# A change to a kernel

A Trainium2 kernel in raw Bass for eight cores. Each change is traced through the code before it is run; then its result is given, and at the end why.

## The inputs

From the reference program:

~~~python
kernel_name = 'mk_adj_preln_d2_adj_r2_b9fc50'
~~~

The reference program's inputs, by name, type and shape, before any split over the cores:

~~~text
x: float32 [8, 1024, 128]
adj: float32 [8, 1024, 1024]
L0_gnn_fc_w: float32 [128, 1024]
L0_gnn_fc_b: float32 [1024]
L0_gnn_q_w: float32 [128, 1]
L0_gnn_q_b: float32 [1]
L0_gnn_k_w: float32 [128, 1]
L0_gnn_k_b: float32 [1]
L0_gnn_fp_w: float32 [1024, 128]
L0_gnn_fp_b: float32 [128]
L1_gnn_w_se: float32 [3, 128]
L1_gnn_b_se: float32 [3]
L1_gnn_conv1_w: float32 [128, 128, 1]
L1_gnn_bn1_g: float32 [128]
L1_gnn_bn1_b: float32 [128]
L1_gnn_bn1_m: float32 [128]
L1_gnn_bn1_v: float32 [128]
L1_gnn_conv2_w: float32 [128, 128, 17]
L1_gnn_bn2_g: float32 [128]
L1_gnn_bn2_b: float32 [128]
L1_gnn_bn2_m: float32 [128]
L1_gnn_bn2_v: float32 [128]
L1_gnn_w_msg: float32 [128, 128]
L1_gnn_b_msg: float32 [128]
L1_gnn_w_ih: float32 [384, 256]
L1_gnn_b_ih: float32 [384]
L1_gnn_w_hh: float32 [384, 128]
L1_gnn_b_hh: float32 [384]
~~~

## The kernel

This version passes the check below. Parts that the changes do not touch are left out, as marked.

~~~python
import math
from contextlib import ExitStack
import numpy as np
import concourse.bass as bass
from concourse import mybir
F32 = mybir.dt.float32
F32R = mybir.dt.float32r
ALU = mybir.AluOpType
ACT = mybir.ActivationFunctionType
AX = mybir.AxisListType
CORES = 8
P = 128
N, D, H, S = 1024, 128, 8, 3
T = N // P
HALF = N // 2
W = D + 1
TAPS = 17
PAD = TAPS // 2
EPS = 1e-5
SLOPE = 0.01
HALF_C = math.exp(30.0)
HALF_SPAN = (1.0 - SLOPE) / 2
WARM_UP = 18
RING = 16
R_ROWS = 2
PARTS = ((0, 5), (5, T))
JOBS = [(h, 0, T) for h in range(H - 2)] + [(h, *part) for part in PARTS for h in (H - 2, H - 1)]
JOB_OF_HEAD = [[job[0] for job in JOBS].index(h) for h in range(H)]
JOBS_DONE = (len(JOBS) - 2, len(JOBS))
ROWS_PROD, ROWS_SQ_N, ROWS_SQ_M = (0, 4), (32, 2), (64, 2)
DIST_ROWS = 64 + 2 * S
FEATURES = 96
VEC = {}
_at = 0
for _name, _cols in (("ident", P), ("fcb", H), ("kq_w", 2), ("qk_b", 2), ("bn", 8), ("b_gate", 6), ("b_dist", 2),
                     ("dist_scale", 2), ("minus_lo", 2), ("fp_b", D), ("b_msg", D)):
    VEC[_name] = (_at, _at + _cols)
    _at += _cols
VEC_COLS = _at
VEC_FIRST = VEC["fp_b"][0]
KQ = 2 * H
LATE = {"w_msg": (0, D), "conv1": (D, 2 * D), "w_dist": (2 * D, 2 * D + FEATURES),
        "w_hh": (2 * D + FEATURES, 2 * D + FEATURES + 3 * D)}
LATE_COLS = 2 * D + FEATURES + 3 * D
RAW_COLS = TAPS * D + 6 * D
def build(nc, x, adj_t_in, fc_t_in, fp_in, vecs_in, late_in, raw_in, out, r_dram):
    with ExitStack() as ctx:
        def sb(name, shape, dt=F32):
            return ctx.enter_context(nc.sbuf_tensor(name, shape, dt))
        def sem(name):
            return ctx.enter_context(nc.semaphore(name))
        with nc.sbuf_tensor("ring", [P, RING, N], F32) as ring, nc.sbuf_tensor("adj_t", [P, T, N], F32) as adj_t, \
                nc.sbuf_tensor("x_in", [P, T, D], F32) as x_in, nc.sbuf_tensor("h0", [P, T, D], F32) as h0:
# ... lines 54 to 56 left out
        kern_hi_tiles = sb("kern_hi_tiles", [P, T, N], F32R)
        msg_lo = sb("msg_lo", [P, T, D], F32R)
        msg_hi = sb("msg_hi", [P, T, D], F32R)
        h0_t = sb("h0_t", [P, N])
        y = sb("y", [P, T, D])
        with nc.sbuf_tensor("values2", [P, T, W], F32) as values2, nc.sbuf_tensor("values3", [P, T, W], F32) as values3:
            pass
        dist_l, dist_r = sb("dist_l", [P, T * W], F32R)[:, 0:N], sb("dist_r", [P, T * W], F32R)[:, 0:N]
        values = [sb(f"values{i}", [P, T, W]) for i in range(2)] + [values2, values3]
        r_row = [sb(f"r_row{i}", [P, N]) for i in range(R_ROWS)]
        kq_sb = sb("kq_sb", [P, T, 2 * H])
        k_low = sb("k_low", [P, T, H])
# ... lines 69 to 77 left out
        w_kq, w_val = w_all[:, 0:KQ], w_all[:, KQ:].rearrange("p (h d) -> p h d", h=2)
# ... lines 79 to 85 left out
        vecs = sb("vecs", [P, VEC_COLS])
# ... lines 87 to 91 left out
        b_gate = sb("b_gate", [P, 3])
        with nc.sbuf_tensor("fc_t", [P, H, D], F32) as fc_t, nc.sbuf_tensor("fp", [P, H, D], F32) as fp:
            pass
        conv2_hi = sb("conv2_hi", [P, TAPS, D], F32R)
        conv2_lo = sb("conv2_lo", [P, TAPS, D], F32R)
        w_ih_hi = sb("w_ih_hi", [P, 2, 3 * D], F32R)
        w_ih_lo = sb("w_ih_lo", [P, 2, 3 * D], F32R)
        conv_hi = sb("conv_hi", [P, N + 2 * PAD], F32R)
        conv_lo = sb("conv_lo", [P, N + 2 * PAD], F32R)
        nmp_hi, nmp_lo = dist_l, dist_r
        x_conv_hi = sb("x_conv_hi", [P, N], F32R)
        x_conv_lo = sb("x_conv_lo", [P, N], F32R)
        h0_hi, h0_lo = conv_hi[:, PAD:PAD + N], conv_lo[:, PAD:PAD + N]
        w_val_hi, w_val_lo = x_conv_hi[:, 0:(H - 2) * D], x_conv_lo[:, 0:(H - 2) * D]
# ... lines 106 to 108 left out
        h1_t = layer1[:, 2, :]
# ... lines 110 to 115 left out
        conv_raw, h1_biased, x1_t = ring[:, 9, :], ring[:, 10, :], ring[:, 11, :]
        dist_raw = [ring[:, 12, :], ring[:, 13, :]]
        x_conv = ring[:, 14, :]
        r_gate, gh_half, z_gate = ring[:, 12, :], ring[:, 13, :], ring[:, 15, :]
        step, kept = ring[:, 0, :], ring[:, 1, :]
        out_t = ring[:, 2, :]
        ln = []
# ... lines 123 to 129 left out
        ln_shift = sb("ln_shift", [P, T])
        def vec(name):
            return vecs[:, VEC[name][0]:VEC[name][1]]
        ident, bn = vec("ident"), vec("bn").rearrange("p (l v) -> p l v", l=2)
        b_gate_in = vec("b_gate").rearrange("p (s g) -> p s g", s=2)
        b_dist, dist_scale, minus_lo = vec("b_dist"), vec("dist_scale"), vec("minus_lo")
        w_msg, conv1_w, w_dist, w_hh = (late[:, a:b] for a, b in (LATE["w_msg"], LATE["conv1"], LATE["w_dist"],
                                                                 LATE["w_hh"]))
        banks = ctx.enter_context(nc.psum_tensor("banks", [P, 8, HALF], F32))
        def bank_pair(i):
            return banks[:, i:i + 2, :].rearrange("p c n -> p (c n)")
        o_ps = [banks[:, 0:3, :], banks[:, 3:6, :]]
        slot_b = bank_pair(6)
        q0_ps = bank_pair(1)
        w_kq_ps, bias_ps = banks[:, 5, 3 * P:3 * P + KQ], banks[:, 4, 0:H]
        kq_cols = w_kq_ps.rearrange("p (i h) -> p h i", i=2)
        w_first_ps = banks[:, 0, 0:2 * D]
        kt_ps, km_ps = banks[0:H, 0, 2 * P:3 * P], banks[:, 0, 3 * P:3 * P + H]
        kqv_ps = banks[:, 3:6, 0:3 * (KQ + D)].rearrange("p b (k c) -> p b k c", k=3)
# ... lines 149 to 152 left out
        conv2_ps = [banks[:, 3, :], banks[:, 0, :]]
        dist_ps = [bank_pair(1), bank_pair(4)]
        x1_turn_ps, nmp_ps = bank_pair(6), bank_pair(6)
        gate_h_ps, gate_r_ps, gate_z_ps = bank_pair(1), bank_pair(4), bank_pair(6)
        gate_n_ps = [banks[:, 0, :], banks[:, 3, :]]
        def first_values(t):
            return kqv_ps[:, t // 3, t % 3, KQ:]
        def o_block(j, i):
            return o_ps[j % 2][:, i // 3, (i % 3) * W:(i % 3 + 1) * W]
# ... lines 162 to 165 left out
        late_loaded, raw_loaded = sem("late_loaded"), sem("raw_loaded")
# ... lines 167 to 169 left out
        w_product, bout_product = sem("w_product"), sem("bout_product")
        kq_product, bias_product = sem("kq_product"), sem("bias_product")
        w_val_ready, w_kq_ready = sem("w_val_ready"), sem("w_kq_ready")
# ... lines 173 to 188 left out
        h0_hi_ready, h0_split = sem("h0_hi_ready"), sem("h0_split")
        w_val_hi_ready, w_val_split = sem("w_val_hi_ready"), sem("w_val_split")
# ... lines 191 to 193 left out
        h1_turned, h1_t_ready = sem("h1_turned"), sem("h1_t_ready")
# ... lines 195 to 203 left out
        nmp_product, nmp_hi_ready, nmp_ready = sem("nmp_product"), sem("nmp_hi_ready"), sem("nmp_ready")
        conv2_product, conv2_added = sem("conv2_product"), sem("conv2_added")
        x_conv_hi_ready, x_conv_ready = sem("x_conv_hi_ready"), sem("x_conv_ready")
        gate_h_product, gate_r_product = sem("gate_h_product"), sem("gate_r_product")
        gate_z_product, gate_n_product = sem("gate_z_product"), sem("gate_n_product")
        gh_ready, r_ready, rgh_ready = sem("gh_ready"), sem("r_ready"), sem("rgh_ready")
        z_tanh_ready, kept_half_ready, kept_ready = sem("z_tanh_ready"), sem("kept_half_ready"), sem("kept_ready")
        n_added, n_ready, step_ready = sem("n_added"), sem("n_ready"), sem("step_ready")
        step_scaled, out_ready = sem("step_scaled"), sem("out_ready")
        out_stored = [sem(f"out_stored{i}") for i in range(2)]
        def block(buf, t):
            return buf[:, t * P:(t + 1) * P]
        def half(buf, i):
            return buf[:, i * HALF:(i + 1) * HALF]
        def tile_slot(j, t):
            return (T * j + t) % RING
        def token_columns(part):
            return slice(PARTS[part][0] * P, PARTS[part][1] * P)
        def pieces(part):
            a, b = PARTS[part][0] * P, PARTS[part][1] * P
            cuts = [a] + [c for c in (HALF,) if a < c < b] + [b]
            return [slice(c, d) for c, d in zip(cuts, cuts[1:])]
        LN_PARTS = (((0, 4), (4, T)), PARTS)
        LATE_TAPS = 4
        def values_done(h, t):
            if h < 2:
                return T * h + t + 1
            return T * 2 * (h // 2) + T * (t // (T // 2)) + 2 * (t % (T // 2)) + h % 2 + 1
        blk = ctx.enter_context(nc.Block())
        def load_x(eng, part):
            span = slice(*LN_PARTS[0][part])
            eng.dma_start(x_in[:, span, :], x[:, span, :]).then_inc(x_loaded[part], 16)
        @blk.sync
        def _(sp):
            load_x(sp, 0)
            sp.dma_start(vecs[:, 0:VEC_FIRST], vecs_in[:, 0:VEC_FIRST]).then_inc(vecs_loaded[0], 16)
            sp.dma_start(fc_t.rearrange("p h i -> p (h i)"), fc_t_in).then_inc(fc_loaded, 16)
            sp.dma_start(fp.rearrange("p h d -> p (h d)"), fp_in).then_inc(fp_loaded, 16)
            sp.dma_start(vecs[:, VEC_FIRST:], vecs_in[:, VEC_FIRST:]).then_inc(vecs_loaded[1], 16)
            for i in range(T // 2):
                sp.dma_start(adj_t[:, 2 * i:2 * i + 2, :], adj_t_in[:, 2 * i:2 * i + 2, :]).then_inc(adj_loaded[i], 16)
            sp.wait_ge(r_stored, 16)
            for h in range(1, H):
                if h >= R_ROWS:
                    sp.wait_ge(tile_filled, T * (JOB_OF_HEAD[h - R_ROWS] + 1))
                sp.dma_start(r_row[h % R_ROWS][:, :], r_dram[h:h + 1, :].to_broadcast([P, N]))\
                  .then_inc(r_loaded[h % R_ROWS], 16)
                if h == R_ROWS - 1:
                    sp.dma_start(raw, raw_in).then_inc(raw_loaded, 16)
                    sp.dma_start(late[:, :], late_in).then_inc(late_loaded, 16)
            for i in range(2):
                sp.wait_ge(out_ready, i + 1)
                sp.dma_start(half(out, i), half(out_t, i)).then_inc(out_stored[i], 16)
            for i in range(2):
                sp.wait_ge(out_stored[i], 16)
        @blk.gpsimd
        def _(pool):
            pool.memset(ones[:, :], 1.0).then_inc(consts_ready, 1)
            pool.memset(minus_half[:, :], -0.5).then_inc(consts_ready, 1)
            def rstd(layer, part):
                s, span = ln[layer], slice(*LN_PARTS[layer][part])
                pool.wait_ge(s["s_mv"], part + 1)
                pool.tensor_scalar(s["var"][:, span], s["mv"][:, span, 1], EPS, None, ALU.add).then_inc(s["s_var"], 1)
                pool.wait_ge(s["s_var"], part + 1)
                pool.tensor_tensor(s["rstd"][:, span], s["var"][:, span], minus_half[:, span], ALU.pow)\
                    .then_inc(s["s_rstd"], 1)
            pool.wait_ge(consts_ready, 2)
            rstd(0, 0)
            rstd(0, 1)
            pool.wait_ge(w_kq_ready, 1)
            pool.tensor_scalar(wq_rep[:, :], ones[:, :], w_kq[:, H:H + 1], None, ALU.mult).then_inc(wq_rep_ready, 1)
            pool.wait_ge(vecs_loaded[0], 16)
            pool.tensor_scalar(bn_tmp[:, :, 0], bn[:, :, 3], EPS, None, ALU.add).then_inc(bn_step, 1)
            pool.wait_ge(bn_step, 1)
            pool.tensor_tensor(bn_tmp[:, :, 1], bn_tmp[:, :, 0], minus_half[:, 0:2], ALU.pow).then_inc(bn_step, 1)
            rstd(1, 0)
            rstd(1, 1)
        @blk.tensor
        def _(pe):
            pe.wait_ge(consts_ready, 1)
            for _ in range(WARM_UP):
                pe.matmul(block(slot_b, 0), ones[:, :], ones[:, :], start=True, stop=True)
            def turn_h0(part):
                pe.wait_ge(ln[0]["s_out"], part + 1)
                pe.wait_ge(h0_act_ready, part + 1)
                for t in range(*LN_PARTS[0][part]):
                    last = pe.transpose(block(slot_b, t), h0[:, t, :], ident)
                last.then_inc(h0_turned, 1)
            def score_bias():
                pe.wait_ge(kq_sum_rep_ready, 1)
                pe.matmul(bias_ps, kq_sum_rep[:, :], vec("fcb"), start=True, stop=True).then_inc(bias_product, 1)
            def first_value_weights():
                pe.wait_ge(fp_loaded, 16)
                for h in range(2):
                    last = pe.matmul(block(w_first_ps, h), fc_t[:, h, :], fp[:, h, :], start=True, stop=True)
                last.then_inc(w_product, 1)
            def other_value_weights():
                pe.wait_ge(values_ready, 2 * T)
                for h in range(2, H):
                    last = pe.matmul(block(w_rest_ps, h - 2), fc_t[:, h, :], fp[:, h, :], start=True, stop=True)
                last.then_inc(w_product, 1)
            def scores_and_values(t):
                last = pe.matmul(kqv_ps[:, t // 3, t % 3, :], block(h0_t, t), w_all[:, 0:KQ + D], start=True, stop=True)
                if t in (5, T - 1):
                    last.then_inc(k_scored, 1)
            def head_values(h):
                for t in range(T):
                    last = pe.matmul(block(slot_b, t), block(h0_t, t), w_val[:, h, :], start=True, stop=True)
                    if t % (T // 2) == T // 2 - 1:
                        last.then_inc(z_ready, 1)
            def pair_values(k):
                pe.wait_ge(values_ready, T * (k + 2))
                pe.wait_ge(h0_split, 1)
                pe.wait_ge(w_val_split, 1)
                cols = slice(k // 2 * 2 * D, (k // 2 + 1) * 2 * D)
                for i in range(T // 2):
                    t = k % 2 * (T // 2) + i
                    slot = slot_b[:, i * 2 * D:(i + 1) * 2 * D]
                    pe.matmul(slot, block(h0_hi, t), w_val_hi[:, cols], start=True, stop=False)
                    pe.matmul(slot, block(h0_hi, t), w_val_lo[:, cols], start=False, stop=False)
                    last = pe.matmul(slot, block(h0_lo, t), w_val_hi[:, cols], start=False, stop=True)
                last.then_inc(z_ready, 1)
            def spread_q0(i):
                cols = slice(i * N // 4, (i + 1) * N // 4)
                pe.matmul(q0_ps[:, cols], wq_rep[:, :], h0_t[:, cols], start=True, stop=True).then_inc(q0_product, 1)
            pe.wait_ge(vecs_loaded[0], 16)
            pe.wait_ge(fc_loaded, 16)
            for h in range(H):
                last = pe.matmul(kq_cols[:, h, :], fc_t[:, h, :], vec("kq_w"), start=True, stop=True)
            last.then_inc(kq_product, 1)
            turn_h0(0)
            score_bias()
            first_value_weights()
            turn_h0(1)
            pe.wait_ge(w_kq_ready, 1)
            pe.wait_ge(w_val_ready, 1)
            pe.wait_ge(b_sum_ready, 1)
# ... lines 341 to 346 left out
            pe.wait_ge(k_part_ready, 1)
            pe.transpose(kt_ps, k_part[:, :], ident).then_inc(k_part_turned, 1)
            spread_q0(1)
            pe.wait_ge(k_diag_ready, 1)
            pe.matmul(km_ps, ones[0:H, :], k_diag[:, :], start=True, stop=True).then_inc(k_max_spread, 1)
            spread_q0(2)
            spread_q0(3)
            head_values(1)
            def turn_query_rows():
                pe.wait_ge(r_col_ready, 1)
                pe.wait_ge(values_ready, T)
                pe.matmul(rt_ps, r_col[:, :, :].rearrange("p h t -> p (h t)"), ident, start=True, stop=True)\
                  .then_inc(r_turned, 1)
            def output_bias():
                pe.wait_ge(fp_acc_ready, H)
                pe.wait_ge(vecs_loaded[1], 16)
                pe.wait_ge(values_ready, T * 5)
                pe.matmul(bout_ps, ones[:, :], fp_acc[:, :], start=True, stop=False)
                pe.matmul(bout_ps, ident, vec("fp_b"), start=False, stop=True).then_inc(bout_product, 1)
            def turn_h1(part):
                pe.wait_ge(ln[1]["s_out"], part + 1)
                if part == 0:
                    pe.wait_ge(values_ready, T * H)
                a, b = PARTS[part]
                for t in range(a, b):
                    last = pe.transpose(block(h1_turn_ps[part], t - a), h1[:, t, :], ident)
                last.then_inc(h1_turned, 1)
# ... lines 374 to 398 left out
            def project(ps, w, part, rows, done):
                for cols in pieces(part):
                    last = pe.matmul(ps[0:rows, cols], w, h1_t[:, cols], start=True, stop=True)
                last.then_inc(done, 1)
            def messages(part):
                for t in range(*PARTS[part]):
                    last = pe.matmul(block(msg_ps, t), block(h1_t, t), w_msg, start=True, stop=True)
                last.then_inc(msg_product, 1)
# ... lines 407 to 435 left out
            def turn_x1():
                pe.wait_ge(msg_added, 2)
                for t in range(T):
                    last = pe.transpose(block(x1_turn_ps, t), x1[:, t, :], ident)
                last.then_inc(x1_turned, 1)
            def distances(m):
                if m == 0:
                    pe.wait_ge(dist_ready, 1)
                    pe.wait_ge(s_read, 2)
                elif m == 1:
                    pe.wait_ge(conv_hi_ready, 2)
                else:
                    pe.wait_ge(kern_ready, m - 1)
                for i in range(2):
                    last = pe.matmul(half(dist_ps[m % 2], i), block(dist_l, m)[0:DIST_ROWS, :],
                                     half(dist_r, i)[0:DIST_ROWS, :], start=True, stop=True)
                last.then_inc(dist_product, 1)
            def pass_messages(m):
                if m == 0:
                    pe.wait_ge(msg_split, 1)
                    pe.wait_ge(x1_t_ready, 1)
                pe.wait_ge(kern_split, m + 1)
                terms = ((msg_hi, kern_hi), (msg_lo, kern_hi), (msg_hi, kern_lo))
                for i in range(2):
                    for n, (sent, tiles) in enumerate(terms):
                        last = pe.matmul(half(nmp_ps, i), sent[:, m, :], half(tiles[m], i), start=(m == 0 and n == 0),
                                         stop=(m == T - 1 and n == len(terms) - 1), skip_group_check=True)
                if m == T - 1:
                    last.then_inc(nmp_product, 1)
            def from_in(g, i):
                hi, lo = ((x_conv_hi, x_conv_lo), (nmp_hi, nmp_lo))[i]
                w_hi, w_lo = w_ih_hi[:, i, g * D:(g + 1) * D], w_ih_lo[:, i, g * D:(g + 1) * D]
                return [(w_hi, hi), (w_hi, lo), (w_lo, hi)]
            def gate(slots, early, late_terms, done, by_halves=False):
                for first, group in ((True, early), (False, late_terms)):
                    if not first and group:
                        pe.wait_ge(nmp_ready, 2)
                    for i in range(2):
                        for n, (w, v) in enumerate(group):
                            ends = n == len(group) - 1 and (not first or not late_terms)
                            last = pe.matmul(slots[i], w, half(v, i), start=(first and n == 0), stop=ends,
                                             skip_group_check=True)
                        if group is (late_terms or early) and (by_halves or i == 1):
                            last.then_inc(done, 1)
            def hidden(g):
                return [(w_hh[:, g * D:(g + 1) * D], h1_t)]
            def halves(slot):
                return [half(slot, 0), half(slot, 1)]
            pe.wait_ge(late_loaded, 16)
            project_part(0)
            pe.wait_ge(conv_filled, 1)
# ... lines 487 to 493 left out
            for m in range(T):
                pass_messages(m)
            pe.wait_ge(kern_ready, T)
            gate(halves(gate_h_ps), hidden(2), [], gate_h_product)
            pe.wait_ge(x_conv_ready, 2)
            gate(halves(gate_r_ps), hidden(0) + from_in(0, 0), from_in(0, 1), gate_r_product, by_halves=True)
            gate(gate_n_ps, from_in(2, 0), from_in(2, 1), gate_n_product, by_halves=True)
            gate(halves(gate_z_ps), hidden(1) + from_in(1, 0), from_in(1, 1), gate_z_product, by_halves=True)
        @blk.scalar
        def _(act):
            def copy(dst, src):
                return act.activation(dst, src, ACT.Copy)
            load_x(act, 1)
# ... lines 507 to 510 left out
                                          scale=ln[0]["rstd"][:, t:t + 1])
                last.then_inc(h0_act_ready, 1)
            act.wait_ge(kq_product, 1)
            copy(w_kq, w_kq_ps).then_inc(w_kq_ready, 1)
            act.wait_ge(h0_turned, 1)
            act.activation(half(h0_t, 0), half(slot_b, 0), ACT.Relu).then_inc(h0_t_ready[0], 1)
            act.wait_ge(w_product, 1)
            copy(w_val[:, 0:2, :].rearrange("p h d -> p (h d)"), w_first_ps).then_inc(w_val_ready, 1)
            act.wait_ge(q0_ready, 1)
            act.activation(half(r_row[0], 0), half(r_row[0], 0), ACT.Exp, scale=-HALF_SPAN).then_inc(r0_half_ready, 1)
            act.wait_ge(k_low_ready, 1)
            act.activation(p_col[:, :, :], k_low[:, :, :], ACT.Exp, scale=HALF_SPAN).then_inc(p_half_ready, 1)
            act.wait_ge(q0_ready, 2)
            act.activation(half(r_row[0], 1), half(r_row[0], 1), ACT.Exp, scale=-HALF_SPAN).then_inc(r0_half_ready, 1)
            act.wait_ge(p_half_ready, 1)
            act.activation(p_col[:, :, :], p_col[:, :, :], ACT.Square, scale=HALF_C)
            act.activation(v_col[:, :, :], k_low[:, :, :], ACT.Exp, scale=SLOPE).then_inc(pv_ready, 1)
            act.wait_ge(pv_ready, 1)
            def scale_values(h):
                for t in range(T):
                    if h > 0 and t % (T // 2) == 0:
                        act.wait_ge(z_ready, 2 * (h - 1) + t // (T // 2) + 1)
                    if t == 0:
                        copy(values[h][:, :, D:W], v_col[:, :, h:h + 1])
                    act.activation(values[h][:, t, 0:D], first_values(t) if h == 0 else block(slot_b, t), ACT.Copy,
                                   scale=v_col[:, t, h:h + 1]).then_inc(values_ready, 1)
            def scale_pair(k):
                act.wait_ge(z_ready, 2 + k + 1)
                heads = (k // 2 * 2 + 2, k // 2 * 2 + 3)
                if k % 2 == 0:
                    for h in heads:
                        copy(values[h % 4][:, :, D:W], v_col[:, :, h:h + 1])
                for i in range(T // 2):
                    t = k % 2 * (T // 2) + i
                    for h in heads:
                        act.activation(values[h % 4][:, t, 0:D], slot_b[:, (2 * i + h % 2) * D:(2 * i + h % 2 + 1) * D],
                                       ACT.Copy, scale=v_col[:, t, h:h + 1]).then_inc(values_ready, 1)
            def query_rows():
                act.wait_ge(q_ready, 1)
                act.activation(r_col[:, :, :], r_col[:, :, :], ACT.Exp, scale=-HALF_SPAN).then_inc(r_half_ready, 1)
                act.wait_ge(r_half_ready, 1)
                act.activation(r_col[:, :, :], r_col[:, :, :], ACT.Square, scale=HALF_C).then_inc(r_col_ready, 1)
            def store_query_rows():
                act.wait_ge(r_turned, 1)
                copy(r_turned_sb[:, :], rt_ps).then_inc(r_turned_read, 1)
                act.wait_ge(r_turned_read, 1)
                act.dma_start(r_dram.rearrange("h (t n) -> (h t) n", t=T), r_turned_sb[:, :]).then_inc(r_stored, 16)
# ... lines 558 to 560 left out
            scale_values(1)
            copy(h0_hi, h0_t[:, :]).then_inc(h0_hi_ready, 1)
            for k in range(-1, H - 2):
                if k >= 0:
                    scale_pair(k)
                else:
                    act.wait_ge(w_product, 2)
                    copy(w_val_hi, w_rest_ps).then_inc(w_val_hi_ready, 1)
                    act.wait_ge(ln[0]["s_out"], 2)
                    act.wait_ge(h0_act_ready, 2)
                    act.activation(y[:, :, :], h0[:, :, :], ACT.Relu).then_inc(y_ready, 1)
                if k == 2:
                    act.wait_ge(bout_product, 1)
                    copy(b_out[:, :], bout_ps).then_inc(b_out_ready, 1)
                    act.wait_ge(raw_loaded, 16)
                    copy(conv2_hi[:, :, :].rearrange("p k o -> p (k o)"), taps_raw).then_inc(split_hi_ready, 1)
                elif k == 3:
                    copy(w_ih_hi[:, :, :].rearrange("p i n -> p (i n)"), ih_raw).then_inc(split_hi_ready, 1)
            def tanh_y(part):
                act.wait_ge(head_added, JOBS_DONE[part])
                span = slice(*PARTS[part])
                act.activation(y_tanh[:, span, :], y[:, span, :], ACT.Tanh, scale=0.5).then_inc(y_tanh_ready, 1)
            def copy_h1_t(part):
                act.wait_ge(h1_turned, part + 1)
                act.activation(h1_t[:, token_columns(part)], h1_turn_ps[part], ACT.Relu).then_inc(h1_t_ready, 1)
            def conv_input(part):
                cols = token_columns(part)
                act.wait_ge(conv1_product, part + 1)
                act.activation(conv_hi[:, PAD + cols.start:PAD + cols.stop], conv1_ps[:, cols], ACT.Relu,
                               bias=bn_aff[:, 0, 1:2], scale=bn_aff[:, 0, 0:1]).then_inc(conv_filled, 1)
                act.activation(conv_raw[:, cols], conv1_ps[:, cols], ACT.Relu, bias=bn_aff[:, 0, 1:2],
                               scale=bn_aff[:, 0, 0:1]).then_inc(conv_hi_ready, 1)
            def dist_features(part):
                cols = token_columns(part)
                act.wait_ge(s_product, part + 1)
                for side, (r0, r1), func in ((0, (0, 64), ACT.Identity), (0, (64, DIST_ROWS), ACT.Square),
                                             (1, (0, 32), ACT.Identity), (1, (32, 64), ACT.Square),
                                             (1, (64, DIST_ROWS), ACT.Identity)):
                    scale = dist_scale[r0:r1, side:side + 1] if func == ACT.Identity else 1.0
                    last = act.activation(dist_raw[side][r0:r1, cols], feature_ps[r0:r1, cols], func,
                                          bias=b_dist[r0:r1, side:side + 1], scale=scale)
                last.then_inc(s_read, 1)
# ... lines 603 to 618 left out
            def split_kernel_hi(m):
                act.wait_ge(masked_ready, m + 1)
                copy(kern_hi[m], kern[m]).then_inc(kern_hi_ready, 1)
            def conv_hi_part(i):
                act.wait_ge(conv2_added, i + 1)
                act.activation(half(x_conv_hi, i), half(x_conv, i), ACT.Relu).then_inc(x_conv_hi_ready, 1)
            act.wait_ge(x1_turned, 1)
            copy(x1_t[:, :], x1_turn_ps).then_inc(x1_t_ready, 1)
            for m in range(T):
                act.wait_ge(dist_product, m + 1)
# ... lines 629 to 636 left out
            for i in range(2):
                copy(half(nmp_hi, i), half(nmp_ps, i)).then_inc(nmp_hi_ready, 1)
            act.wait_ge(gate_h_product, 1)
            act.activation(gh_half[:, :], gate_h_ps, ACT.Identity, bias=b_gate[:, 2:3], scale=0.5).then_inc(gh_ready, 1)
            for i in range(2):
                act.wait_ge(gate_r_product, i + 1)
# ... lines 643 to 645 left out
                act.wait_ge(n_added, i + 1)
                act.activation(half(r_gate, i), half(r_gate, i), ACT.Tanh, bias=b_gate_in[:, 0, 2:3])\
                   .then_inc(n_ready, 1)
            for i in range(2):
                act.wait_ge(gate_z_product, i + 1)
                act.activation(half(z_gate, i), half(gate_z_ps, i), ACT.Tanh, bias=b_gate[:, 1:2], scale=0.5)\
                   .then_inc(z_tanh_ready, 1)
        @blk.vector
        def _(dve):
            def moments(layer, src, part):
                s, (a, b) = ln[layer], LN_PARTS[layer][part]
                for t in range(a, b):
                    last = dve.bn_stats(s["stats"][:, t, :], src[:, t, :])
                last.then_inc(s["s_stats"], 1)
                dve.wait_ge(s["s_stats"], part + 1)
                for t in range(a, b):
                    last = dve.bn_aggr(s["mv"][:, t, :], s["stats"][:, t, :])
                last.then_inc(s["s_mv"], 1)
            def normalise(layer, src, dst, part):
                s, (a, b) = ln[layer], LN_PARTS[layer][part]
# ... lines 666 to 681 left out
            dve.tensor_scalar(kq_sum_rep[:, :], ones[:, :], vec("kq_w")[:, 0:1], vec("kq_w")[:, 1:2], ALU.mult, ALU.add)\
               .then_inc(kq_sum_rep_ready, 1)
            dve.tensor_tensor(qk_b_sum[:, :], vec("qk_b")[:, 0:1], vec("qk_b")[:, 1:2], ALU.add)\
# ... lines 685 to 717 left out
            def query_columns():
                dve.tensor_tensor(r_col[:, :, :].rearrange("p h t -> p t h"), kq_sb[:, :, H:KQ],
                                  q_shift[:, None, :].to_broadcast([P, T, H]), ALU.add).then_inc(q_shifted, 1)
                dve.wait_ge(q_shifted, 1)
                dve.tensor_scalar(r_col[:, :, :], r_col[:, :, :], 0.0, None, ALU.max).then_inc(q_ready, 1)
            def sum_output_bias():
                for h in range(H):
                    if h == 0:
                        dve.tensor_scalar(fp_acc[:, :], fp[:, 0, :], vec("fcb")[:, 0:1], None, ALU.mult)\
                           .then_inc(fp_acc_ready, 1)
                        continue
                    dve.wait_ge(fp_acc_ready, h)
                    dve.scalar_tensor_tensor(out=fp_acc[:, :], in0=fp[:, h, :], scalar=vec("fcb")[:, h:h + 1],
                                             in1=fp_acc[:, :], op0=ALU.mult, op1=ALU.add).then_inc(fp_acc_ready, 1)
            def add_output_bias():
                dve.wait_ge(b_out_ready, 1)
                dve.wait_ge(head_added, 5)
                dve.tensor_tensor(y[:, :, :], y[:, :, :], b_out[:, None, :].to_broadcast([P, T, D]), ALU.add)\
                   .then_inc(y_ready, 1)
# ... lines 737 to 792 left out
            def split_lo(n, lo, whole, hi):
                dve.wait_ge(split_hi_ready, n + 1)
                dve.tensor_tensor(lo, whole, hi.bitcast(F32), ALU.subtract).then_inc(split_ready, 1)
            def first_output(part):
                span = slice(*PARTS[part])
                dve.wait_ge(y_tanh_ready, part + 1)
                dve.scalar_tensor_tensor(out=x1[:, span, :], in0=y_tanh[:, span, :], scalar=0.5,
                                         in1=x_in[:, span, :], op0=ALU.mult, op1=ALU.add).then_inc(x1_ready, 1)
                dve.wait_ge(x1_ready, part + 1)
                moments(1, x1, part)
            def split_conv_in(part):
                cols = token_columns(part)
                padded = slice(PAD + cols.start, PAD + cols.stop)
                dve.wait_ge(conv_hi_ready, part + 1)
                dve.tensor_tensor(conv_lo[:, padded], conv_raw[:, cols], conv_hi[:, padded].bitcast(F32),
                                  ALU.subtract).then_inc(conv_lo_ready, 1)
            def messages(part):
                a, b = PARTS[part]
                dve.wait_ge(vecs_loaded[1], 16)
                dve.wait_ge(msg_product, part + 1)
                dve.tensor_tensor(msg[:, a:b, :], msg_ps[:, token_columns(part)].rearrange("p (t d) -> p t d", d=D),
                                  vec("b_msg")[:, None, :].to_broadcast([P, b - a, D]), ALU.add).then_inc(msg_added, 1)
                dve.wait_ge(msg_added, part + 1)
                dve.tensor_scalar(msg[:, a:b, :], msg[:, a:b, :], 0.0, None, ALU.max).then_inc(msg_ready, 1)
            def split_features():
                dve.wait_ge(s_hi_ready, 1)
                for i, buf in enumerate((dist_l, dist_r)):
                    last = dve.scalar_tensor_tensor(out=buf[0:DIST_ROWS, :], in0=buf[0:DIST_ROWS, :].bitcast(F32),
                                                    scalar=minus_lo[0:DIST_ROWS, i:i + 1],
                                                    in1=dist_raw[i][0:DIST_ROWS, :], op0=ALU.mult, op1=ALU.add)
                last.then_inc(dist_ready, 1)
            def mask_kernel(m):
                dve.wait_ge(kern_ready, m + 1)
                dve.tensor_tensor(kern[m], kern[m], adj_t[:, m, :], ALU.mult).then_inc(masked_ready, 1)
            def split_messages():
                dve.wait_ge(msg_hi_ready, 1)
                dve.wait_ge(x1_ready, 2)
                dve.tensor_tensor(msg_lo[:, :, :], msg, msg_hi[:, :, :].bitcast(F32), ALU.subtract).then_inc(msg_split, 1)
            def split_kernel_lo(m):
                dve.wait_ge(kern_hi_ready, m + 1)
                dve.tensor_tensor(kern_lo[m], kern[m], kern_hi[m].bitcast(F32), ALU.subtract).then_inc(kern_split, 1)
            def conv_add(i):
                dve.wait_ge(conv2_product, i + 1)
                dve.wait_ge(h1_biased_ready, 1)
                dve.scalar_tensor_tensor(out=half(x_conv, i), in0=conv2_ps[i], scalar=bn_aff[:, 1, 0:1],
                                         in1=half(h1_biased, i), op0=ALU.mult, op1=ALU.add).then_inc(conv2_added, 1)
            def conv_lo_part(i):
                dve.wait_ge(x_conv_hi_ready, i + 1)
                dve.scalar_tensor_tensor(out=half(x_conv_lo, i), in0=half(x_conv, i), scalar=0.0,
                                         in1=half(x_conv_hi, i).bitcast(F32), op0=ALU.max,
                                         op1=ALU.subtract).then_inc(x_conv_ready, 1)
# ... lines 844 to 846 left out
            dve.wait_ge(h0_hi_ready, 1)
            dve.tensor_tensor(h0_lo, h0_t[:, :], h0_hi.bitcast(F32), ALU.subtract).then_inc(h0_split, 1)
            dve.wait_ge(w_val_hi_ready, 1)
            dve.tensor_tensor(w_val_lo, w_rest_ps, w_val_hi.bitcast(F32), ALU.subtract).then_inc(w_val_split, 1)
            score_tiles(1)
            for j in range(len(JOBS)):
# ... lines 853 to 862 left out
                elif j == 2:
                    dve.tensor_scalar(x_in[:, :, :], x_in[:, :, :], 0.5, None, ALU.add).then_inc(x_half_ready, 1)
                elif j == 3:
                    split_lo(0, conv2_lo[:, :, :].rearrange("p k o -> p (k o)"), taps_raw,
                             conv2_hi[:, :, :].rearrange("p k o -> p (k o)"))
                elif j == 4:
                    add_output_bias()
                    split_lo(1, w_ih_lo[:, :, :].rearrange("p i n -> p (i n)"), ih_raw,
                             w_ih_hi[:, :, :].rearrange("p i n -> p (i n)"))
                elif j == JOBS_DONE[0] - 1:
                    dve.wait_ge(x_half_ready, 1)
                    first_output(0)
                    normalise(1, x1, h1, 0)
# ... lines 876 to 896 left out
                dve.tensor_tensor(half(nmp_lo, i), half(nmp_ps, i), half(nmp_hi, i).bitcast(F32), ALU.subtract)\
                   .then_inc(nmp_ready, 1)
            dve.wait_ge(x1_t_ready, 1)
            dve.scalar_tensor_tensor(out=kept[:, :], in0=h1_t[:, :], scalar=0.5, in1=x1_t[:, :], op0=ALU.mult,
                                     op1=ALU.add).then_inc(kept_half_ready, 1)
            dve.wait_ge(gh_ready, 1)
            for i in range(2):
                dve.wait_ge(r_ready, i + 1)
                dve.scalar_tensor_tensor(out=half(gh_half, i), in0=half(r_gate, i), scalar=1.0, in1=half(gh_half, i),
                                         op0=ALU.add, op1=ALU.mult).then_inc(rgh_ready, 1)
            for i in range(2):
                dve.wait_ge(gate_n_product, i + 1)
                dve.wait_ge(rgh_ready, i + 1)
                dve.tensor_tensor(half(r_gate, i), gate_n_ps[i], half(gh_half, i), ALU.add).then_inc(n_added, 1)
            dve.wait_ge(kept_half_ready, 1)
            for i in range(2):
                dve.wait_ge(n_ready, i + 1)
                dve.tensor_tensor(half(step, i), half(h1_t, i), half(r_gate, i), ALU.subtract).then_inc(step_ready, 1)
                dve.scalar_tensor_tensor(out=half(kept, i), in0=half(r_gate, i), scalar=0.5, in1=half(kept, i),
                                         op0=ALU.mult, op1=ALU.add).then_inc(kept_ready, 1)
            for i in range(2):
                dve.wait_ge(z_tanh_ready, i + 1)
                dve.wait_ge(step_ready, i + 1)
                dve.tensor_tensor(half(out_t, i), half(z_gate, i), half(step, i), ALU.mult).then_inc(step_scaled, 1)
                dve.wait_ge(step_scaled, i + 1)
                dve.wait_ge(kept_ready, i + 1)
                dve.scalar_tensor_tensor(out=half(out_t, i), in0=half(out_t, i), scalar=0.5, in1=half(kept, i),
                                         op0=ALU.mult, op1=ALU.add).then_inc(out_ready, 1)
def _side_by_side(columns, widths):
    joined = np.zeros((P, sum(widths)), np.float32)
    at = 0
    for a, width in zip(columns, widths):
        joined[:a.shape[0], at:at + width] = a
        at += width
    return joined
def kernel(**inputs):
# ... lines 933 to 935 left out
    def l0(name):
        return a["L0_gnn_" + name]
    def l1(name):
        return a["L1_gnn_" + name]
    def rows(v):
        return np.broadcast_to(v.reshape(1, -1), (P, v.size))
    def by_gate(v):
        return v.reshape(3, P).T
    b_dist = np.zeros((FEATURES, 2), np.float32)
# ... lines 945 to 962 left out
        ident=np.eye(P, dtype=np.float32), k_rep=np.broadcast_to(l0("k_w"), (P, P)),
        q_rep=np.broadcast_to(l0("q_w"), (P, P)), fcb=l0("fc_b").reshape(H, D).T,
        kq_w=np.concatenate([l0("k_w"), l0("q_w")], axis=1),
        qk_b=np.concatenate([rows(l0("q_b")), rows(l0("k_b"))], axis=1),
        bn=np.stack([l1(f"bn{i}_{v}") for i in (1, 2) for v in "gbmv"], axis=1),
        b_gate=np.concatenate([by_gate(l1("b_ih")), by_gate(l1("b_hh"))], axis=1),
        b_dist=b_dist, dist_scale=dist_scale, minus_lo=minus_lo, fp_b=rows(l0("fp_b")), b_msg=rows(l1("b_msg")))
    vecs = _side_by_side([vec_parts[n] for n in VEC], [hi - lo for lo, hi in VEC.values()])
# ... lines 971 to 975 left out
        fc_t=np.ascontiguousarray(l0("fc_w").reshape(D, H, D).transpose(2, 1, 0).reshape(P, H * D)),
        fp=np.ascontiguousarray(l0("fp_w").reshape(H, D, D).transpose(1, 0, 2).reshape(P, H * D)),
        vecs=vecs, late=late, raw=np.ascontiguousarray(np.concatenate([taps, w_ih], axis=1)))
# ... lines 979 to 984 left out
    args = [nc.dram_tensor(name, v.shape, F32, kind="ExternalInput").ap() for name, v in in_maps[0].items()]
    out = nc.dram_tensor("out_t", (D, N), F32, kind="ExternalOutput").ap()
    r_dram = nc.dram_tensor("r_rows", (H, N), F32, kind="Internal").ap()
# ... lines 988 to 991 left out
~~~

## The check

Each version is built for the chip and then run in the instruction-level simulator with its race detector on. The run must end, and the outputs must be finite and agree with the reference within bounds. A version can fail by a data race, a semaphore race, a deadlock, NaN or inf, wrong values, a read of memory that it has not written, or a refusal by the build. The simulator fills memory that was never written with NaN and refuses most reads of bytes that still belong to an earlier tile.

## Change 1, to the kernel above

~~~diff
--- before.py
+++ after.py
@@ -13,6 +13,7 @@
 N, D, H, S = 1024, 128, 8, 3
 T = N // P
 HALF = N // 2
+QUARTER = N // 4
 W = D + 1
 TAPS = 17
 PAD = TAPS // 2
@@ -20,7 +21,7 @@
 SLOPE = 0.01
 HALF_C = math.exp(30.0)
 HALF_SPAN = (1.0 - SLOPE) / 2
-WARM_UP = 18
+WARM_UP = (18, 4)
 RING = 16
 R_ROWS = 2
 PARTS = ((0, 5), (5, T))
@@ -32,13 +33,14 @@
 FEATURES = 96
 VEC = {}
 _at = 0
-for _name, _cols in (("ident", P), ("fcb", H), ("kq_w", 2), ("qk_b", 2), ("bn", 8), ("b_gate", 6), ("b_dist", 2),
+for _name, _cols in (("kq_w", 2), ("ident", P), ("fcb", H), ("qk_b", 2), ("bn", 8), ("b_gate", 6), ("b_dist", 2),
                      ("dist_scale", 2), ("minus_lo", 2), ("fp_b", D), ("b_msg", D)):
     VEC[_name] = (_at, _at + _cols)
     _at += _cols
 VEC_COLS = _at
 VEC_FIRST = VEC["fp_b"][0]
 KQ = 2 * H
+KQ_WIDE = P // 2
 LATE = {"w_msg": (0, D), "conv1": (D, 2 * D), "w_dist": (2 * D, 2 * D + FEATURES),
         "w_hh": (2 * D + FEATURES, 2 * D + FEATURES + 3 * D)}
 LATE_COLS = 2 * D + FEATURES + 3 * D
@@ -57,12 +59,18 @@
         kern_hi_tiles = sb("kern_hi_tiles", [P, T, N], F32R)
         msg_lo = sb("msg_lo", [P, T, D], F32R)
         msg_hi = sb("msg_hi", [P, T, D], F32R)
-        h0_t = sb("h0_t", [P, N])
+        with nc.sbuf_tensor("h0_t", [P, N], F32) as h0_t:
+            pass
+        x_conv_hi = sb("x_conv_hi", [P, N], F32R)
         y = sb("y", [P, T, D])
+        with nc.sbuf_tensor("values0", [P, T, W], F32) as values0, nc.sbuf_tensor("values1", [P, T, W], F32) as values1:
+            pass
+        values = [values0, values1]
+        h1_hi, h1_lo = sb("h1_hi", [P, T * W], F32R), sb("h1_lo", [P, T * W], F32R)
         with nc.sbuf_tensor("values2", [P, T, W], F32) as values2, nc.sbuf_tensor("values3", [P, T, W], F32) as values3:
             pass
         dist_l, dist_r = sb("dist_l", [P, T * W], F32R)[:, 0:N], sb("dist_r", [P, T * W], F32R)[:, 0:N]
-        values = [sb(f"values{i}", [P, T, W]) for i in range(2)] + [values2, values3]
+        values += [values2, values3]
         r_row = [sb(f"r_row{i}", [P, N]) for i in range(R_ROWS)]
         kq_sb = sb("kq_sb", [P, T, 2 * H])
         k_low = sb("k_low", [P, T, H])
@@ -94,12 +102,13 @@
             pass
         conv2_hi = sb("conv2_hi", [P, TAPS, D], F32R)
         conv2_lo = sb("conv2_lo", [P, TAPS, D], F32R)
+        w_hh_hi = sb("w_hh_hi", [P, 3 * D], F32R)
+        w_hh_lo = sb("w_hh_lo", [P, 3 * D], F32R)
         w_ih_hi = sb("w_ih_hi", [P, 2, 3 * D], F32R)
         w_ih_lo = sb("w_ih_lo", [P, 2, 3 * D], F32R)
         conv_hi = sb("conv_hi", [P, N + 2 * PAD], F32R)
         conv_lo = sb("conv_lo", [P, N + 2 * PAD], F32R)
         nmp_hi, nmp_lo = dist_l, dist_r
-        x_conv_hi = sb("x_conv_hi", [P, N], F32R)
         x_conv_lo = sb("x_conv_lo", [P, N], F32R)
         h0_hi, h0_lo = conv_hi[:, PAD:PAD + N], conv_lo[:, PAD:PAD + N]
         w_val_hi, w_val_lo = x_conv_hi[:, 0:(H - 2) * D], x_conv_lo[:, 0:(H - 2) * D]
@@ -141,8 +150,7 @@
         o_ps = [banks[:, 0:3, :], banks[:, 3:6, :]]
         slot_b = bank_pair(6)
         q0_ps = bank_pair(1)
-        w_kq_ps, bias_ps = banks[:, 5, 3 * P:3 * P + KQ], banks[:, 4, 0:H]
-        kq_cols = w_kq_ps.rearrange("p (i h) -> p h i", i=2)
+        w_kq_ps, bias_ps = banks[:, 5, :].rearrange("p (h c) -> p h c", h=H), banks[:, 4, 0:H]
         w_first_ps = banks[:, 0, 0:2 * D]
         kt_ps, km_ps = banks[0:H, 0, 2 * P:3 * P], banks[:, 0, 3 * P:3 * P + H]
         kqv_ps = banks[:, 3:6, 0:3 * (KQ + D)].rearrange("p b (k c) -> p b k c", k=3)
@@ -153,8 +161,10 @@
         conv2_ps = [banks[:, 3, :], banks[:, 0, :]]
         dist_ps = [bank_pair(1), bank_pair(4)]
         x1_turn_ps, nmp_ps = bank_pair(6), bank_pair(6)
-        gate_h_ps, gate_r_ps, gate_z_ps = bank_pair(1), bank_pair(4), bank_pair(6)
+        gate_h_ps, gate_r_ps = bank_pair(1), bank_pair(4)
         gate_n_ps = [banks[:, 0, :], banks[:, 3, :]]
+        gate_z_pieces = [(slice(0, HALF), banks[:, 6, :]), (slice(HALF, HALF + QUARTER), banks[:, 7, 0:QUARTER]),
+                         (slice(HALF + QUARTER, N), banks[:, 1, 0:QUARTER])]
         def first_values(t):
             return kqv_ps[:, t // 3, t % 3, KQ:]
         def o_block(j, i):
@@ -204,13 +214,15 @@
         nmp_product, nmp_hi_ready, nmp_ready = sem("nmp_product"), sem("nmp_hi_ready"), sem("nmp_ready")
         conv2_product, conv2_added = sem("conv2_product"), sem("conv2_added")
         x_conv_hi_ready, x_conv_ready = sem("x_conv_hi_ready"), sem("x_conv_ready")
+        h1_hi_ready, h1_split = sem("h1_hi_ready"), sem("h1_split")
+        w_hh_hi_ready, w_hh_split = sem("w_hh_hi_ready"), sem("w_hh_split")
         gate_h_product, gate_r_product = sem("gate_h_product"), sem("gate_r_product")
         gate_z_product, gate_n_product = sem("gate_z_product"), sem("gate_n_product")
         gh_ready, r_ready, rgh_ready = sem("gh_ready"), sem("r_ready"), sem("rgh_ready")
-        z_tanh_ready, kept_half_ready, kept_ready = sem("z_tanh_ready"), sem("kept_half_ready"), sem("kept_ready")
+        z_tanh_ready, kept_ready = sem("z_tanh_ready"), sem("kept_ready")
         n_added, n_ready, step_ready = sem("n_added"), sem("n_ready"), sem("step_ready")
         step_scaled, out_ready = sem("step_scaled"), sem("out_ready")
-        out_stored = [sem(f"out_stored{i}") for i in range(2)]
+        out_stored = [sem(f"out_stored{i}") for i in range(3)]
         def block(buf, t):
             return buf[:, t * P:(t + 1) * P]
         def half(buf, i):
@@ -251,10 +263,10 @@
                 if h == R_ROWS - 1:
                     sp.dma_start(raw, raw_in).then_inc(raw_loaded, 16)
                     sp.dma_start(late[:, :], late_in).then_inc(late_loaded, 16)
-            for i in range(2):
+            for i, (cols, _) in enumerate(gate_z_pieces):
                 sp.wait_ge(out_ready, i + 1)
-                sp.dma_start(half(out, i), half(out_t, i)).then_inc(out_stored[i], 16)
-            for i in range(2):
+                sp.dma_start(out[:, cols], out_t[:, cols]).then_inc(out_stored[i], 16)
+            for i in range(len(gate_z_pieces)):
                 sp.wait_ge(out_stored[i], 16)
         @blk.gpsimd
         def _(pool):
@@ -278,10 +290,16 @@
             pool.tensor_tensor(bn_tmp[:, :, 1], bn_tmp[:, :, 0], minus_half[:, 0:2], ALU.pow).then_inc(bn_step, 1)
             rstd(1, 0)
             rstd(1, 1)
+            pool.wait_ge(h1_t_ready, 2)
+            pool.tensor_copy(h1_hi[:, 0:N], h1_t[:, :]).then_inc(h1_hi_ready, 1)
+            pool.wait_ge(h1_hi_ready, 1)
+            pool.tensor_tensor(h1_lo[:, 0:N], h1_t[:, :], h1_hi[:, 0:N].bitcast(F32), ALU.subtract).then_inc(h1_split, 1)
         @blk.tensor
         def _(pe):
             pe.wait_ge(consts_ready, 1)
-            for _ in range(WARM_UP):
+            for i in range(sum(WARM_UP)):
+                if i == WARM_UP[0]:
+                    pe.wait_ge(ln[0]["s_mv"], 2)
                 pe.matmul(block(slot_b, 0), ones[:, :], ones[:, :], start=True, stop=True)
             def turn_h0(part):
                 pe.wait_ge(ln[0]["s_out"], part + 1)
@@ -329,7 +347,7 @@
             pe.wait_ge(vecs_loaded[0], 16)
             pe.wait_ge(fc_loaded, 16)
             for h in range(H):
-                last = pe.matmul(kq_cols[:, h, :], fc_t[:, h, :], vec("kq_w"), start=True, stop=True)
+                last = pe.matmul(w_kq_ps[:, h, :], fc_t[:, h, :], vecs[:, 0:KQ_WIDE], start=True, stop=True)
             last.then_inc(kq_product, 1)
             turn_h0(0)
             score_bias()
@@ -478,7 +496,8 @@
                         if group is (late_terms or early) and (by_halves or i == 1):
                             last.then_inc(done, 1)
             def hidden(g):
-                return [(w_hh[:, g * D:(g + 1) * D], h1_t)]
+                w_hi, w_lo = w_hh_hi[:, g * D:(g + 1) * D], w_hh_lo[:, g * D:(g + 1) * D]
+                return [(w_hi, h1_hi), (w_hi, h1_lo), (w_lo, h1_hi)]
             def halves(slot):
                 return [half(slot, 0), half(slot, 1)]
             pe.wait_ge(late_loaded, 16)
@@ -494,11 +513,19 @@
             for m in range(T):
                 pass_messages(m)
             pe.wait_ge(kern_ready, T)
+            pe.wait_ge(w_hh_split, 1)
+            pe.wait_ge(h1_split, 1)
             gate(halves(gate_h_ps), hidden(2), [], gate_h_product)
             pe.wait_ge(x_conv_ready, 2)
             gate(halves(gate_r_ps), hidden(0) + from_in(0, 0), from_in(0, 1), gate_r_product, by_halves=True)
             gate(gate_n_ps, from_in(2, 0), from_in(2, 1), gate_n_product, by_halves=True)
-            gate(halves(gate_z_ps), hidden(1) + from_in(1, 0), from_in(1, 1), gate_z_product, by_halves=True)
+            for i, (cols, slot) in enumerate(gate_z_pieces):
+                if i == 2:
+                    pe.wait_ge(gh_ready, 1)
+                terms = hidden(1) + from_in(1, 0) + from_in(1, 1)
+                for n, (w, v) in enumerate(terms):
+                    last = pe.matmul(slot, w, v[:, cols], start=(n == 0), stop=(n == len(terms) - 1))
+                last.then_inc(gate_z_product, 1)
         @blk.scalar
         def _(act):
             def copy(dst, src):
@@ -511,7 +538,7 @@
                                           scale=ln[0]["rstd"][:, t:t + 1])
                 last.then_inc(h0_act_ready, 1)
             act.wait_ge(kq_product, 1)
-            copy(w_kq, w_kq_ps).then_inc(w_kq_ready, 1)
+            copy(w_kq.rearrange("p (i h) -> p h i", i=2), w_kq_ps[:, :, 0:2]).then_inc(w_kq_ready, 1)
             act.wait_ge(h0_turned, 1)
             act.activation(half(h0_t, 0), half(slot_b, 0), ACT.Relu).then_inc(h0_t_ready[0], 1)
             act.wait_ge(w_product, 1)
@@ -576,6 +603,8 @@
                     copy(conv2_hi[:, :, :].rearrange("p k o -> p (k o)"), taps_raw).then_inc(split_hi_ready, 1)
                 elif k == 3:
                     copy(w_ih_hi[:, :, :].rearrange("p i n -> p (i n)"), ih_raw).then_inc(split_hi_ready, 1)
+                    act.wait_ge(late_loaded, 16)
+                    copy(w_hh_hi[:, :], w_hh).then_inc(w_hh_hi_ready, 1)
             def tanh_y(part):
                 act.wait_ge(head_added, JOBS_DONE[part])
                 span = slice(*PARTS[part])
@@ -646,10 +675,9 @@
                 act.wait_ge(n_added, i + 1)
                 act.activation(half(r_gate, i), half(r_gate, i), ACT.Tanh, bias=b_gate_in[:, 0, 2:3])\
                    .then_inc(n_ready, 1)
-            for i in range(2):
+            for i, (cols, slot) in enumerate(gate_z_pieces):
                 act.wait_ge(gate_z_product, i + 1)
-                act.activation(half(z_gate, i), half(gate_z_ps, i), ACT.Tanh, bias=b_gate[:, 1:2], scale=0.5)\
-                   .then_inc(z_tanh_ready, 1)
+                act.activation(z_gate[:, cols], slot, ACT.Tanh, bias=b_gate[:, 1:2], scale=0.5).then_inc(z_tanh_ready, 1)
         @blk.vector
         def _(dve):
             def moments(layer, src, part):
@@ -869,6 +897,9 @@
                     add_output_bias()
                     split_lo(1, w_ih_lo[:, :, :].rearrange("p i n -> p (i n)"), ih_raw,
                              w_ih_hi[:, :, :].rearrange("p i n -> p (i n)"))
+                elif j == 5:
+                    dve.wait_ge(w_hh_hi_ready, 1)
+                    dve.tensor_tensor(w_hh_lo[:, :], w_hh, w_hh_hi[:, :].bitcast(F32), ALU.subtract).then_inc(w_hh_split, 1)
                 elif j == JOBS_DONE[0] - 1:
                     dve.wait_ge(x_half_ready, 1)
                     first_output(0)
@@ -897,8 +928,7 @@
                 dve.tensor_tensor(half(nmp_lo, i), half(nmp_ps, i), half(nmp_hi, i).bitcast(F32), ALU.subtract)\
                    .then_inc(nmp_ready, 1)
             dve.wait_ge(x1_t_ready, 1)
-            dve.scalar_tensor_tensor(out=kept[:, :], in0=h1_t[:, :], scalar=0.5, in1=x1_t[:, :], op0=ALU.mult,
-                                     op1=ALU.add).then_inc(kept_half_ready, 1)
+            dve.tensor_tensor(kept[:, :], h1_t[:, :], x1_t[:, :], ALU.add).then_inc(kept_ready, 1)
             dve.wait_ge(gh_ready, 1)
             for i in range(2):
                 dve.wait_ge(r_ready, i + 1)
@@ -908,19 +938,17 @@
                 dve.wait_ge(gate_n_product, i + 1)
                 dve.wait_ge(rgh_ready, i + 1)
                 dve.tensor_tensor(half(r_gate, i), gate_n_ps[i], half(gh_half, i), ALU.add).then_inc(n_added, 1)
-            dve.wait_ge(kept_half_ready, 1)
             for i in range(2):
                 dve.wait_ge(n_ready, i + 1)
                 dve.tensor_tensor(half(step, i), half(h1_t, i), half(r_gate, i), ALU.subtract).then_inc(step_ready, 1)
-                dve.scalar_tensor_tensor(out=half(kept, i), in0=half(r_gate, i), scalar=0.5, in1=half(kept, i),
-                                         op0=ALU.mult, op1=ALU.add).then_inc(kept_ready, 1)
-            for i in range(2):
+            dve.wait_ge(kept_ready, 1)
+            for i, (cols, _) in enumerate(gate_z_pieces):
                 dve.wait_ge(z_tanh_ready, i + 1)
-                dve.wait_ge(step_ready, i + 1)
-                dve.tensor_tensor(half(out_t, i), half(z_gate, i), half(step, i), ALU.mult).then_inc(step_scaled, 1)
+                dve.wait_ge(step_ready, 1 if i == 0 else 2)
+                dve.scalar_tensor_tensor(out=out_t[:, cols], in0=z_gate[:, cols], scalar=1.0, in1=step[:, cols],
+                                         op0=ALU.subtract, op1=ALU.mult).then_inc(step_scaled, 1)
                 dve.wait_ge(step_scaled, i + 1)
-                dve.wait_ge(kept_ready, i + 1)
-                dve.scalar_tensor_tensor(out=half(out_t, i), in0=half(out_t, i), scalar=0.5, in1=half(kept, i),
+                dve.scalar_tensor_tensor(out=out_t[:, cols], in0=out_t[:, cols], scalar=0.5, in1=kept[:, cols],
                                          op0=ALU.mult, op1=ALU.add).then_inc(out_ready, 1)
 def _side_by_side(columns, widths):
     joined = np.zeros((P, sum(widths)), np.float32)
~~~

### Trace

Step 1. The diff, hunk by hunk.
- Constants: `QUARTER`; `WARM_UP = (18, 4)`; `kq_w` moves to the front of `vecs`; `KQ_WIDE = 64`.
- SBUF: `h0_t` is allocated and released at once, and `x_conv_hi` follows it. `values0/1` are released, and `h1_hi/h1_lo` follow. `w_hh_hi/lo` are added after `conv2_lo`.
- PSUM: `w_kq_ps` becomes all of bank 5. The z gate becomes three pieces in banks 6, 7 and 1.
- Semaphores: four split semaphores and `out_stored2` are added, and `kept_half_ready` goes.
- SP: three output stores.
- Pool: `h1_hi` and `h1_lo`.
- PE: a second warm-up part behind `ln[0]["s_mv"]`, wide kq products, `hidden` in three terms, the z gate by pieces.
- ACT: strided `w_kq` copy, `w_hh_hi`, z tanh by pieces.
- DVE: `w_hh_lo` at j == 5, and new algebra at the tail.

Step 2. kq products. `vecs[:, 0:KQ_WIDE]` holds the two kq_w columns and 62 columns of `ident`, all inside the first vecs load, which PE waits for with `vecs_loaded[0]`. Head h writes columns 64h..64h+63: h=0 gives 0..63, h=4 gives 256..319, h=7 gives 448..511, so bank 5 is exactly filled. Each start clears the bank's written bits but not its data, and no group accumulates here. ACT copies `w_kq_ps[:, :, 0:2]`, an [P,8,2] view, into w_kq as "p h i", which matches. Until `w_kq_ready`, the printed PE lines write banks 6 and 7 (turns), 4 (bias) and 0 (first weights), so bank 5 meets no collision. This closes on `pe.wait_ge(w_kq_ready, 1)`.

Step 3. Warm-up. Matmuls 0..17 run, then matmul 18 waits for `s_mv` at 2. That comes from DVE `moments` of layer 0, which reads x. The calls are in left-out lines, but `moments` itself waits only on `s_stats`. The printed parts show no PE product needed for it.

Step 4. The `h0_t` alias. `with nc.sbuf_tensor("h0_t", ...) as h0_t: pass` releases 4096 bytes per partition, and the next allocation, `x_conv_hi` [P, N] F32R, has the same size and takes those bytes. This is how the kernel places fc_t and fp under conv2_hi. Who writes x_conv_hi first? Not the convolution: `w_val_hi, w_val_lo = x_conv_hi[:, 0:(H - 2) * D], ...` is unchanged, so w_val_hi now lies on columns 0..767 of `h0_t`.

Are all readers of h0_t finished before that write? On ACT the order is `scale_values(1)`, `copy(h0_hi, h0_t[:, :]).then_inc(h0_hi_ready, 1)`, then at k=-1 `act.wait_ge(w_product, 2)` and `copy(w_val_hi, w_rest_ps)`. ACT's own read precedes its write in program order, but `w_product` 2 does not show it finished. PE's fp32 readers for head 1 are covered, because w_product 2 comes after `pe.wait_ge(values_ready, 2 * T)`, that is 16.

Step 5. The remaining reader is DVE: `dve.wait_ge(h0_hi_ready, 1)`, then `dve.tensor_tensor(h0_lo, h0_t[:, :], h0_hi.bitcast(F32), ALU.subtract).then_inc(h0_split, 1)`. It reads all 1024 columns of h0_t. Does ACT's w_val_hi write wait for `h0_split`? The printed waiter for h0_split is PE's `pair_values`. That function also waits for `w_val_split`, which needs w_val_hi_ready, so it can only run after the write. Could w_product 2 come through DVE's subtraction indirectly? `other_value_weights` waits only for ACT's values_ready 16, which ACT reaches before issuing the h0_hi copy. On DVE, what follows h0_lo is `w_val_lo`, which itself waits for w_val_hi_ready. A PE wait on any later DVE work, placed before other_value_weights, would therefore be a cycle. Only h0_split itself could order the two, and no line shown puts such a wait before the write.

With numbers: values_ready = 16 lets PE make w_rest_ps and raise w_product to 2 while ACT copies h0_hi. ACT then raises h0_hi_ready to 1 and may start w_val_hi at once. DVE is released by the same increment, and two engines access columns 0..767 together, one reading and one writing. If DVE is still busy with earlier work, it reads weights instead of h0, and h0_lo is wrong too. In the old layout h0_t had its own bytes, so this wait was not needed. This is an unordered read against a write.

Step 6. The h1 alias. h1_hi and h1_lo (1032 words each) take values0 and values1. Heads 4 and 5 are the last users. Pool writes after `h1_t_ready` 2, which follows `turn_h1(1)` on PE. The call order there is left out, but the second LayerNorm part follows head_added for all ten jobs, and so the last use. Pool reads SBUF only. `h1_lo` waits for h1_hi_ready, which the Trainium skill's warning about Q7 cores asks for only across cores. PE waits `h1_split`.

Step 7. w_hh. ACT waits `late_loaded` 16 before its copy. DVE at j == 5 waits w_hh_hi_ready. JOBS has ten entries, so JOBS_DONE[0] - 1 = 7 and the branch j == 5 is reachable. ACT k=3 is already required at j=4 by `split_lo(1, ...)`, so no new cycle appears. fc_t and fp (8192 bytes) lie under conv2_hi (8704 bytes), so w_hh_hi does not touch them.

Step 8. z pieces. Columns 0..511, 512..767 and 768..1023 go to bank 6, bank 7 and bank 1. Bank 1 waits for `gh_ready`, after ACT has read gate_h_ps. Banks 6 and 7 held nmp; the r gate has already waited nmp_ready 2, behind both readers. Nine terms per piece accumulate, each piece in its own bank.

Step 9. Tail algebra. 0.5·(z−1)·(h1−n) + h1 + x1 equals the old 0.5·z·(h1−n) + 0.5·n + 0.5·h1 + x1. step_ready reaches 2 before pieces 1 and 2, which use the second half. SP waits out_ready 1, 2, 3, each raised once.

Step 10. Space: h0_t's sharing saves 4096 bytes and w_hh adds 3072, so SBUF shrinks by 1024.

Step 11. Forecast: the fault is ACT's `copy(w_val_hi, w_rest_ps)` over h0_t while DVE's h0_lo subtraction may be reading it. Forecast: the one fault is ACT's `copy(w_val_hi, w_rest_ps)` over h0_t while DVE's h0_lo subtraction may be reading it. The missing order holds on every schedule, so the race detector should report it before outputs are compared; wrong values rank second.

Verdict before the run: it fails with a data race (chance of passing: 4 in 100).

### Result

The version failed with a data race.

~~~text
RaceCondition: Single-core race (core 0)
WRITE(x_conv_hi) without proper synchronization with prior op READ(h0_t) which is DVE instruction #48, but this WRITE is only synchronized with DVE instructions through #44.
Prior Instruction I-1588 : DVE TensorTensor wait:S[h0_hi_ready]>=1 out=[dt.float32r@conv_lo_set+8:[[1040, 128], [1, 1024]]] in=[dt.float32@h0_t_set:[[1024, 128], [1, 1024]], dt.float32@conv_hi_set+8:[[1040, 128], [1, 1024]]] op=AluOpType.subtract  update:S[h0_split]++1
Current Instruction I-1344 : ACT Activation wait:S[w_product]>=2 out=[dt.float32r@x_conv_hi_set:[[1024, 128], [1, 768]]] in=[dt.float32@banks_set+3072:[[4096, 128], [1, 768]], 0, 1, 0] func=ActivationFunctionType.Copy  update:S[w_val_hi_ready]++1
~~~

## Trying a fix

Step 5 found this fault: I-1344 is ACT's w_val_hi copy into x_conv_hi, ordered with DVE only through #44, while I-1588, #48, reads h0_t. The write needs `h0_split` at 1; a wait directly before it covers that read and leaves the shared bytes in place.

~~~diff
--- before.py
+++ after.py
@@ -593,4 +593,5 @@
                 else:
                     act.wait_ge(w_product, 2)
+                    act.wait_ge(h0_split, 1)
                     copy(w_val_hi, w_rest_ps).then_inc(w_val_hi_ready, 1)
                     act.wait_ge(ln[0]["s_out"], 2)
~~~

ACT raises `h0_hi_ready` before the new wait, and DVE raises `h0_split` before it waits for `w_val_hi_ready`, so the printed lines form no cycle. `h0_split` is raised once and the wait asks for 1. The remaining risks are a left-out DVE wait on later ACT work and a second fault, hidden so far, under `h1_hi`, the z pieces or the SBUF layout; both weigh little. Chance of passing: 87 in 100.

The patched version passed the check.

The run confirms that one wait on `h0_split` closes the race, with no deadlock and no second fault; the patched version was not run on a chip. The patch cures the fault and keeps the sharing. It gives up the overlap of ACT's `w_val_hi` copy with DVE's `h0_lo` subtraction. Giving `h0_t` bytes of its own would remove this race too, at 4096 bytes per partition; the printed lines do not show whether that layout fits.

## Why change 1 failed

The rule, from the message, is that a write must be synchronised with every earlier read of its bytes by another engine. Before the change `h0_t` had bytes of its own, so ACT's write of the weights could not reach what DVE was reading, and no wait was needed.

A chip can be harmed: the Trainium skill's overview calls unsynchronised concurrent access to the same memory a real hazard, and `h0_lo` could be computed from weights.

The trace in hindsight. The forecast was right. Steps 4 and 5 decided it.

Step 10 is right in "so SBUF shrinks by 1024": `w_hh_hi` and `w_hh_lo` add 2 × 384 × 4 = 3072 bytes per partition. `h0_t` sharing saves 4096, and `h1_hi` and `h1_lo` take the places of `values0` and `values1` at equal size, so the difference is 1024. The patched version keeps that saving.

Steps 3 and 6 rest partly on left-out lines: the calls of `moments` and of `turn_h1`. The patched version keeps the `h1_hi`, `w_hh` and z-gate hunks, and with them it passes in the simulator, though no run tested one of them alone; nothing was run on a chip.

To carry over. When a buffer is made to share bytes with another, list every alias of the new owner, here `w_val_hi` inside `x_conv_hi`, and check that the first writes through them are ordered, by a wait of their own or through other waits, after the last reads and writes of the old buffer on every engine, not only on the writer's own.
